# A change to a kernel

A Trainium2 kernel in raw Bass. Each change is traced through the code before it is run; then its result is given, and at the end why.

## The inputs

The reference program's inputs, by name, type and shape:

~~~text
x: float32 [16, 64, 512]
ctx_4096: float32 [16, 64, 512]
itok_BxS2_0_2047: int32 [16, 64]
L0_xattn_Wq: float32 [512, 512]
L0_xattn_Wk: float32 [512, 128]
L0_xattn_Wv: float32 [512, 128]
L0_xattn_Wo: float32 [512, 512]
L0_ffn_A_w: float32 [512, 512]
L0_ffn_B_w: float32 [512, 512]
L0_ffn_Wq_w: float32 [16, 512]
L0_ffn_keys: float32 [64, 16]
~~~

## The kernel

This version passes the check below. Parts that the changes do not touch are left out, as marked.

~~~python
import numpy as np
import concourse.bass as bass
from concourse import mybir
from contextlib import ExitStack
F32 = mybir.dt.float32
F32R = mybir.dt.float32r
I32 = mybir.dt.int32
ALU = mybir.AluOpType
ACT = mybir.ActivationFunctionType
AX = mybir.AxisListType
P = 128
BATCH = 64
D = 512
DK = D // P
HD = 16
KVH = 8
REP = 4
RAW = 2
RAW_Q = 1
# ... lines 20 to 26 stand in the diff
HALF_H = KVH // 2
ROWS = P // 2
QUAD = P // 4
KV = KVH * HD
E = 64
# ... lines 32 to 38 left out
T = TOKENS // P
# ... lines 40 to 46 left out
MAGIC = 1.5 * 2.0 ** 23
TWO_PI = 2 * np.pi
PI_A = float(np.round(TWO_PI * 2 ** 8) / 2 ** 8)
# ... lines 50 to 56 stand in the diff
            return ctx.enter_context(nc.sbuf_tensor(name, shape, dt))
        def pb(name, shape):
            return ctx.enter_context(nc.psum_tensor(name, shape, F32))
        def sem(name):
            return ctx.enter_context(nc.semaphore(name))
        x_sb = sb("x_sb", [P, XN, D])
        cT_in = sb("cT_in", [P, 2, DK, P])
        wq_sb = sb("wq_sb", [P, DK, D])
# ... lines 65 to 68 left out
        wo_hi, wo_lo = sb("wo_hi", [P, REP, D], F32R), sb("wo_lo", [P, REP, D], F32R)
# ... lines 70 to 76 left out
        wo_sb, x2, z_sb, zg = late[:], late[:, 0:2, :], late[:, 2, :], late[:, 3, :]
        with nc.sbuf_tensor("b_sb", [P, DK, D], F32) as b_sb:
            pass
        q_stack = sb("q_stack", [P, PAIRS, 2, REP * BATCH], F32R)
        warm = sb("warm", [P, D], mybir.dt.bfloat16)
        ident = sb("ident", [P, P])
# ... lines 83 to 93 left out
        ang = sb("ang", [P, T, J])
        turns = sb("turns", [P, T, J])
# ... lines 96 to 102 stand in the diff
        neg_sums = xh
        xT_raw = sb("xT_raw", [P, DK, P])
        xT_hi, xT_lo = sb("xT_hi", [P, DK, P], F32R), sb("xT_lo", [P, DK, P], F32R)
# ... lines 106 to 110 left out
        qT_hi = sb("qT_hi", [P, 2, 2, REP, BATCH], F32R)
        qT_lo = sb("qT_lo", [P, 2, 2, REP, BATCH], F32R)
# ... lines 113 to 117 left out
        eT = sb("eT", [P, PAIRS, 2, REP * BATCH])
# ... lines 119 to 132 left out
        res = sb("res", [P, D])
# ... lines 134 to 136 left out
        ps_t0, ps_t1 = ps_t[:, 0, :], ps_t[:, 1, :]
# ... lines 138 to 142 left out
        ROUTE = ps_s[:, :, 0:E]
# ... lines 144 to 149 left out
        def k_block(part, t, c, b):
            rows = slice(QUAD * c, QUAD * (c + 1))
            if t in QUADS:
                return k_pair(part, t)[rows, b].rearrange("p h k -> p (h k)")
            return part[rows, t % 2, b, 2 * (c % 2):2 * (c % 2) + 2, :].rearrange("p h k -> p (h k)")
        def mT_count(t):
            return t + 1 + sum(1 for s in STACKED if s <= t)
        def z_bank(t, half):
# ... lines 158 to 160 left out
                return ps_w1[:, 0:HALF]
            return {T - 4: ps_w0, T - 3: ps_t0, T - 2: ps_s[:, 3, :]}[t][:, 0:HALF]
# ... lines 163 to 170 stand in the diff
            return (ps_t1 if late_tile(t) else ps_s[:, 0, :])[:, 0:2 * HD].rearrange("p (h u) -> p h u", h=2)
        def x2T_of(t):
            return (x2T_hi, x2T_lo) if t < T - 1 else (xT_hi, xT_lo)
        def zT_of(t):
            return (xT_hi, xT_lo) if t == T - 2 else (zT_hi, zT_lo)
        def x2T_bank(t):
            if t == T - 3:
                return ps_w0
            return ps_t0 if t >= T - 2 or late_tile(t + 1) else ps_t1
        def y_bank(t):
            if late_tile(t):
                return ps_t0
            return ps_w1[:] if t < T - 1 else ps_s[:, 2, :]
        def qT_bank(t):
            return ps_t1 if t > LATE else ps_t0
        def xhT_bank(t):
            return ps_t1 if t == 1 or t > FIRST else ps_t0
# ... lines 188 to 194 stand in the diff
            return (ps_w0 if t < T - 2 else ps_w1)[:]
        def up_bank(half):
            return (ps_w0, ps_t0)[half][:, 0:D // 2]
        ld_pos, ld_router, ld_wo, ld_am, ld_b = (sem("ld_" + n) for n in ("pos", "router", "wo", "am", "b"))
        ld_x = [sem(f"ld_x{t}") for t in range(T)]
        ld_c = [sem(f"ld_c{t}") for t in range(T)]
# ... lines 201 to 208 stand in the diff
        v_ones = sem("v_ones")
        rope_step, cs_ok = sem("rope_step"), sem("cs_ok")
        wq_h, wq_l, wkv_h, wkv_l, wkv_l_late = (sem(n) for n in ("wq_h", "wq_l", "wkv_h", "wkv_l", "wkv_l_late"))
        wo_h, wo_l, am_h, am_l, b_h, b_l = (sem(n) for n in ("wo_h", "wo_l", "am_h", "am_l", "b_h", "b_l"))
        route_ps, route_ok = sem("route_ps"), sem("route_ok")
        stat1, rstd1_ok, shift1_ok = sem("stat1"), sem("rstd1_ok"), sem("shift1_ok")
        xh_ok, xhT_ps = sem("xh_ok"), sem("xhT_ps")
        x_raw_ok, x_hi_ok, x_lo_ok = sem("x_raw_ok"), sem("x_hi_ok"), sem("x_lo_ok")
        c_hi_ok, c_lo_ok = sem("c_hi_ok"), sem("c_lo_ok")
        kv_ps, q_ps = sem("kv_ps"), sem("q_ps")
        k_rot, v_st_ok = sem("k_rot"), sem("v_st_ok")
        q_rot, q_r_ok = sem("q_rot"), sem("q_r_ok")
        kT_ps, kT_hi_ok, kT_lo_ok = sem("kT_ps"), sem("kT_hi_ok"), sem("kT_lo_ok")
        qT_ps, qT_hi_ok, qT_lo_ok = sem("qT_ps"), sem("qT_hi_ok"), sem("qT_lo_ok")
# ... lines 223 to 227 left out
        y_ps, x2_ok, mean2_ok, x2_c_ok = sem("y_ps"), sem("x2_ok"), sem("mean2_ok"), sem("x2_c_ok")
        stat2, rstd2_ok = sem("stat2"), sem("rstd2_ok")
        x2T_ps, x2T_hi_ok, x2T_lo_ok = sem("x2T_ps"), sem("x2T_hi_ok"), sem("x2T_lo_ok")
# ... lines 231 to 239 left out
        def _(sp):
            def load_x(t):
                if t >= XN:
                    sp.wait_ge(x2_ok, t - XN + 1)
# ... lines 244 to 259 stand in the diff
                sp.dma_start(cT_in[:, t % 2], cT[t]).then_inc(ld_c[t], 16)
            def stack_sel():
                sp.wait_ge(am_l, DK)
                sp.wait_ge(sel_ok, 2)
                for s in range(2):
                    for c in range(PAIRS):
                        rows = slice(QUAD * c, QUAD * (c + 1))
                        sp.dma_start(k_stack[3 * QUAD:P, s, c].bitcast(F32),
                                     sel[rows].bitcast(F32))\
                          .then_inc(st_sel, 16)
            def stack_k(t):
                sp.wait_ge(k_bd_ok, 2 * t + 2)
                if t - 2 in STACKED:
                    sp.wait_ge(sT_ps, t - 1)
                for c in range(PAIRS):
                    rows, at = slice(QUAD * c, QUAD * (c + 1)), 2 * (c % 2)
# ... lines 276 to 282 left out
            def stack_q(t):
                sp.wait_ge(qT_lo_ok, t + 1)
                if t - 1 in STACKED:
                    sp.wait_ge(sT_ps, t)
                else:
                    sp.wait_ge(b_l, DK)
                for c in range(PAIRS):
                    rows = slice(QUAD * c, QUAD * (c + 1))
                    for n, part in enumerate((qT_hi, qT_hi, qT_lo)):
                        sp.dma_start(q_stack[QUAD * n:QUAD * (n + 1), c].bitcast(F32).rearrange("p b n -> p (b n)"),
                                     part[rows, t % 2].bitcast(F32).rearrange("p b r q -> p (b r q)")).then_inc(st_q[t], 16)
            def store(t):
                sp.wait_ge(res_ok, t + 1)
                sp.dma_start(out[t], res[:]).then_inc(stored, 16)
            load_x(0)
            for half in range(2):
                ks = slice(2 * half, 2 * half + 2)
                sp.dma_start(wkv_sb[:, ks, :], wkv[half]).then_inc(ld_wkv[half], 16)
            for k in range(DK):
                sp.dma_start(wq_sb[:, k, :], wq[k]).then_inc(ld_wq[k], 16)
            load_x(1)
            load_c(1)
            sp.dma_start(router_sb[:], router).then_inc(ld_router, 16)
            sp.dma_start(wo_sb, wo).then_inc(ld_wo, 16)
            load_x(2)
            load_c(2)
# ... lines 309 to 322 stand in the diff
            stack_sel()
            load_x(7)
            load_xT(5)
# ... lines 326 to 330 left out
            load_xT(6)
# ... lines 332 to 335 left out
            load_xT(7)
# ... lines 337 to 342 left out
            for half in range(2):
                cols = slice(D // 2 * half, D // 2 * (half + 1))
                sp.wait_ge(res_ok, T + half)
                sp.dma_start(out[T - 1][:, cols], x2_c[:, cols]).then_inc(stored, 16)
            sp.wait_ge(stored, 16 * T + 16)
        @block.gpsimd
        def _(pool):
            def split_lo(lo, raw, hi, high, low, k):
                pool.wait_ge(high, k + 1)
                pool.tensor_tensor(lo[:, k, :], raw[:, k, :], hi[:, k, :].bitcast(F32),
                                   ALU.subtract).then_inc(low, 1)
            def deviation1(t):
                pool.wait_ge(stat1, 3 * t + 3)
                if t >= 1:
                    pool.wait_ge(xh_ok, min(t, DIRECT))
                if t > DIRECT:
                    pool.wait_ge(cs_q_ok, t - DIRECT)
# ... lines 360 to 366 stand in the diff
                    pool.tensor_scalar(shift1[:], mv1[:, 0:1], rstd1[:], -1.0, ALU.mult, ALU.mult)\
                        .then_inc(shift1_ok, 1)
            def c_low(t):
                pool.wait_ge(c_hi_ok, t - RAW + 1)
                if t > RAW:
                    pool.wait_ge(kv_ps, t)
                pool.tensor_tensor(cT_lo[:], cT_in[:, t % 2], cT_hi[:].bitcast(F32), ALU.subtract)\
                    .then_inc(c_lo_ok, 1)
            def x_low(t):
                pool.wait_ge(x_hi_ok, t - RAW_Q + 1)
                pool.wait_ge(q_ps, t)
                pool.tensor_tensor(xT_lo[:], xT_raw[:], xT_hi[:].bitcast(F32), ALU.subtract).then_inc(x_lo_ok, 1)
            def rotated_q(t):
                pool.wait_ge(q_rot, 2 * t + 2)
                pool.wait_ge(qT_ps, t)
                pool.tensor_tensor(q_r[:].rearrange("p (r k d) -> p k r d", r=REP, k=KVH),
                                   q_a[:].rearrange("p (k r d) -> p k r d", r=REP, k=KVH),
                                   q_b[:].rearrange("p (k r d) -> p k r d", r=REP, k=KVH),
                                   ALU.add).then_inc(q_r_ok, 1)
# ... lines 386 to 406 left out
            def o_low(t):
                pool.wait_ge(oT_hi_ok, t + 1)
                pool.tensor_tensor(oT_lo[:], o_n[:].rearrange("p (b r q) -> p r b q", b=2, r=REP),
                                   oT_hi[:].bitcast(F32), ALU.subtract).then_inc(oT_lo_ok, 1)
# ... lines 411 to 416 left out
            def gated(t):
# ... lines 418 to 421 left out
                pool.tensor_tensor(zg.rearrange("p (e r) -> p e r", r=RANK),
                                   z_sb.rearrange("p (e r) -> p e r", r=RANK),
                                   gate[:].unsqueeze(2).broadcast_to([P, E, RANK]),
                                   ALU.mult).then_inc(zg_ok, 1)
            pool.memset(ident[:], 0.0).then_inc(mask_step, 1)
            pool.memset(head_mask[:], SCALE).then_inc(mask_step, 1)
            for j in range(J):
                f = np.float32(1.0) / np.float32(10000.0) ** np.float32(2 * j / HD)
# ... lines 430 to 435 stand in the diff
            pool.affine_select(out=head_mask[:], in_=head_mask[:], compare_op=ALU.is_ge, fill=0.0, base=0,
                               pattern=[[-HD, KVH]], channel_multiplier=1).then_inc(mask_step, 1)
# ... lines 438 to 443 left out
            pool.tensor_tensor(half_mask[:], head_mask[:, 0:HALF_H], head_mask[:, HALF_H:KVH], ALU.add)\
                .then_inc(mask_ok, 1)
            pool.wait_ge(mask_ok, 1)
            pool.tensor_tensor(pair_mask[:], half_mask[:, 0:2], half_mask[:, 2:4], ALU.add).then_inc(mask_ok, 1)
# ... lines 448 to 470 left out
            def second():
                deviation1(3)
                split_lo(wo_lo, wo_sb, wo_hi, wo_h, wo_l, 1)
                split_lo(wo_lo, wo_sb, wo_hi, wo_h, wo_l, 2)
                split_lo(wo_lo, wo_sb, wo_hi, wo_h, wo_l, 3)
# ... lines 476 to 481 left out
                k_blocks(2, 0)
                k_blocks(2, 1)
# ... lines 484 to 490 stand in the diff
                else:
                    split_lo(b_lo, b_sb, b_hi, b_h, b_l, 0)
# ... lines 493 to 535 left out
        def _(act):
            act.dma_start(pos_sb[:], pos).then_inc(ld_pos, 16)
            act.dma_start(cT_in[:, 0], cT[0]).then_inc(ld_c[0], 16)
            def split_hi(hi, raw, high, k):
                act.activation(hi[:, k, :], raw[:, k, :], ACT.Copy).then_inc(high, 1)
            def c_high(t):
                act.wait_ge(ld_c[t], 16)
                if t > RAW:
                    act.wait_ge(kv_ps, t)
                    act.wait_ge(c_lo_ok, t - RAW)
                act.activation(cT_hi[:], cT_in[:, t % 2], ACT.Copy).then_inc(c_hi_ok, 1)
            def normalise(t):
                act.wait_ge(shift1_ok, t)
                act.wait_ge(xhT_ps, t)
                act.activation(xh[:], x_sb[:, t % XN, :], ACT.Identity, scale=rstd1[:], bias=shift1[:]).then_inc(xh_ok, 1)
            def x_high(t):
                if t > RAW_Q:
                    act.wait_ge(q_ps, t)
                if t < DIRECT:
                    act.wait_ge(xhT_ps, t + 1)
                    raw = xhT_bank(t)[:].rearrange("p (k q) -> p k q", k=DK)
                else:
# ... lines 558 to 567 stand in the diff
            def values_out(t):
                act.wait_ge(kv_ps, t + 1)
                if t < FIRST:
# ... lines 571 to 619 left out
            def o_high(t):
                act.wait_ge(o_ok, t + 1)
                if t >= 1:
                    act.wait_ge(y_ps, t)
# ... lines 624 to 648 left out
            def expert_exps(t):
# ... lines 650 to 652 left out
                act.activation(e_sb[:], s_sb[:], ACT.Exp, scale=rstd2[:], bias=neg_max[:]).then_inc(e_ok, 1)
# ... lines 654 to 661 left out
            def x_raw(t):
                act.wait_ge(xhT_ps, t + 1)
                if t >= 1:
                    act.wait_ge(q_ps, t)
                act.activation(xT_raw[:], xhT_bank(t)[:].rearrange("p (k q) -> p k q", k=DK), ACT.Copy)\
                   .then_inc(x_raw_ok, 1)
            def first():
# ... lines 669 to 676 left out
                act.activation(cs[:, :, 16:24], rem[:, 2], ACT.Sin, scale=-1.0).then_inc(cs_ok, 1)
# ... lines 678 to 680 left out
                for k in range(2):
                    act.wait_ge(ld_wq[k], 16)
# ... lines 683 to 687 left out
                act.wait_ge(ld_wq[2], 16)
# ... lines 689 to 691 left out
                act.wait_ge(ld_wq[3], 16)
# ... lines 693 to 701 left out
                normalise(2)
# ... lines 703 to 708 left out
            def second():
                act.wait_ge(ld_am, 16)
                act.wait_ge(route_ok, 1)
# ... lines 712 to 718 stand in the diff
                k_high(2)
                split_hi(am_hi, am_sb, am_h, 2)
# ... lines 721 to 726 stand in the diff
                split_hi(b_hi, b_sb, b_h, 1)
                x_high(3)
# ... lines 729 to 731 left out
            def step(i):
# ... lines 733 to 738 left out
                if f >= 0:
                    z_first(f)
                    expert_exps(f)
                    z_second(f)
# ... lines 743 to 754 stand in the diff
                o_high(i)
                k_high(p)
                if f >= 0:
                    z_high(f)
                if p + 1 < T:
                    c_high(p + 1)
# ... lines 761 to 768 stand in the diff
                if i > LATE:
                    x2_high(f)
# ... lines 771 to 833 left out
        def _(dve):
            def split_lo(lo, raw, hi, high, low, k):
                dve.wait_ge(high, k + 1)
                dve.tensor_tensor(lo[:, k, :], raw[:, k, :], hi[:, k, :].bitcast(F32), ALU.subtract)\
                   .then_inc(low, 1)
            def statistics1(t):
# ... lines 840 to 842 left out
                if t >= 2:
                    dve.wait_ge(shift1_ok, min(t, DIRECT) - 1)
# ... lines 845 to 847 left out
                dve.bn_aggr(mv1[:], bn1[:]).then_inc(stat1, 1)
                dve.wait_ge(stat1, 3 * t + 2)
# ... lines 850 to 857 stand in the diff
            def table_q(at, t, n):
                return cs_q[:, at:at + HD].rearrange("p (s j) -> p s j", s=2).unsqueeze(1)\
                    .broadcast_to([P, n, 2, J])
            def rotate_k(t):
                dve.wait_ge(kv_ps, t + 1)
                if t >= FIRST:
# ... lines 864 to 872 left out
                dve.tensor_tensor(k_r[:], k_a, k_b[:], ALU.add).then_inc(k_rot, 1)
            def k_low(t):
                dve.wait_ge(kT_hi_ok, t + 1)
                if t >= 1:
                    dve.wait_ge(k_bd_ok, 2 * t)
                dve.tensor_tensor(kT_lo[:], kT_bank(t), kT_hi[:].bitcast(F32), ALU.subtract)\
                   .then_inc(kT_lo_ok, 1)
            def rotate_q(t):
                H = REP * KVH
                dve.wait_ge(q_ps, t + 1)
# ... lines 883 to 886 left out
                if t >= DIRECT:
                    dve.wait_ge(sums_ok, 1)
                    dve.wait_ge(cs_q_ok, t - DIRECT + 1)
                    dve.scalar_tensor_tensor(ps_w0[:], neg_sums[:], mv1[:, 0:1], ps_w0[:], ALU.mult, ALU.add)\
                       .then_inc(q_mean_ok, 1)
                    dve.wait_ge(q_mean_ok, t - DIRECT + 1)
                    angles = table_q
                dve.tensor_tensor(q_a[:].rearrange("p (h s j) -> p h s j", h=H, s=2), w,
                                  angles(0, t, H), ALU.mult).then_inc(q_rot, 1)
                dve.tensor_tensor(q_b[:].rearrange("p (h s j) -> p h s j", h=H, s=2), w[:, :, ::-1, :],
                                  angles(HD, t, H), ALU.mult).then_inc(q_rot, 1)
            def q_low(t):
                dve.wait_ge(qT_hi_ok, t + 1)
                dve.tensor_tensor(qT_lo[:, t % 2].rearrange("p b r q -> p r b q"),
                                  qT_bank(t)[:].rearrange("p (r b q) -> p r b q", r=REP, b=2),
                                  qT_hi[:, t % 2].bitcast(F32).rearrange("p b r q -> p r b q"),
                                  ALU.subtract).then_inc(qT_lo_ok, 1)
# ... lines 904 to 926 left out
            def m_parts(t):
                raw = neg_top_of(t).rearrange("p b h r -> p r (b h)").unsqueeze(2)\
# ... lines 929 to 936 left out
            def attend(t, meanwhile=lambda: None):
# ... lines 938 to 943 left out
                for h in range(2):
                    mm = dve.reciprocal(inv_of(t)[:, h, :], o_s[:, h, :, 1 - h, 0])
                mm.then_inc(o_step, 1)
                dve.wait_ge(o_step, n + 2)
                for h in range(2):
                    mm = dve.tensor_tensor(o_t[:, :, h, :], o_s[:, h, :, h, :],
# ... lines 950 to 955 left out
            def residual(t):
                dve.wait_ge(y_ps, t + 1)
                if t >= 3:
                    dve.wait_ge(res_ok, t - 2)
                if t >= 1:
                    dve.wait_ge(mean2_ok, t)
                dve.scalar_tensor_tensor(x2_of(t), y_bank(t), 1.0, x_sb[:, t % XN, :], ALU.mult, ALU.add,
                                         accum_out=x2_sum[:]).then_inc(x2_ok, 1)
                dve.wait_ge(x2_ok, t + 1)
                if t >= 1:
                    dve.wait_ge(x2_c_ok, t)
                dve.tensor_scalar_mul(x2_mean[:], x2_sum[:], -1.0 / D).then_inc(mean2_ok, 1)
# ... lines 968 to 976 left out
            def x2_low(t):
                hi, lo = x2T_of(t)
                dve.wait_ge(x2T_hi_ok, t + 1)
                dve.tensor_tensor(lo[:], x2T_bank(t)[:].rearrange("p (k q) -> p k q", k=DK),
                                  hi[:].bitcast(F32), ALU.subtract).then_inc(x2T_lo_ok, 1)
            def route(t, meanwhile=lambda: None):
# ... lines 983 to 1000 left out
                dve.scalar_tensor_tensor(e_top[:], s_b[:], TAKEN, e_sb[:], ALU.is_equal, ALU.mult,
                                         accum_out=e_sum[:]).then_inc(top_step, 1)
# ... lines 1003 to 1022 left out
            def result_last():
                t = T - 1
                dve.wait_ge(x2T_ps, T)
                for half in range(2):
                    cols = slice(D // 2 * half, D // 2 * (half + 1))
                    dve.wait_ge(up_ps, T + half)
                    dve.tensor_tensor(x2_c[:, cols], up_bank(half), x2_of(t)[:, cols], ALU.add).then_inc(res_ok, 1)
# ... lines 1030 to 1034 left out
            def z_low(t):
                hi, lo = zT_of(t)
                dve.wait_ge(zT_hi_ok, t + 1)
                dve.tensor_tensor(lo[:], ps_t1[:].rearrange("p (k q) -> p k q", k=DK),
                                  hi[:].bitcast(F32), ALU.subtract).then_inc(zT_lo_ok, 1)
# ... lines 1040 to 1046 stand in the diff
            def first():
                dve.memset(warm[:], 0.0).then_inc(warm_ok, 1)
                dve.wait_ge(ld_x[0], 16)
# ... lines 1050 to 1058 left out
                dve.tensor_tensor(ang[:], pos_f[:].unsqueeze(2).broadcast_to([P, T, J]),
                                  freq[:].unsqueeze(1).broadcast_to([P, T, J]), ALU.mult).then_inc(rope_step, 1)
# ... lines 1061 to 1064 left out
                dve.tensor_scalar(turns[:], turns[:], MAGIC, None, ALU.subtract).then_inc(rope_step, 1)
                dve.wait_ge(rope_step, 4)
                dve.scalar_tensor_tensor(rem[:, 0], turns[:], -PI_A, ang[:], ALU.mult, ALU.add).then_inc(rope_step, 1)
# ... lines 1068 to 1074 left out
                dve.scalar_tensor_tensor(rem[:, 2], turns[:], -PI_C, rem[:, 1], ALU.mult, ALU.add)\
# ... lines 1076 to 1084 left out
                dve.tensor_copy(sel[:].rearrange("p b (h k) -> p b h k", h=2),
                                pick_sum[:].unsqueeze(3).broadcast_to([P, 2, 2, BATCH])).then_inc(sel_ok, 1)
                split_lo(wkv_lo, wkv_sb, wkv_hi, wkv_h, wkv_l_late, 3)
# ... lines 1088 to 1093 stand in the diff
                dve.tensor_tensor(q_b[:].rearrange("p (h s j) -> p h s j", h=H, s=2), w[:, :, ::-1, :],
                                  table(HD, 0, H), ALU.mult).then_inc(q_rot, 1)
                k_low(0)
                dve.wait_ge(q_rot, 1)
                dve.tensor_tensor(w, w, table(0, 0, H), ALU.mult).then_inc(q_rot, 1)
                dve.wait_ge(q_rot, 2)
                dve.tensor_tensor(q_r[:].rearrange("p (r k d) -> p k r d", r=REP, k=KVH),
                                  ps_w0[:].rearrange("p (k r d) -> p k r d", r=REP, k=KVH),
                                  q_b[:].rearrange("p (k r d) -> p k r d", r=REP, k=KVH),
                                  ALU.add).then_inc(q_r_ok, 1)
# ... lines 1104 to 1110 left out
                k_low(1)
                rotate_q(1)
                x_low(2)
# ... lines 1114 to 1119 stand in the diff
                top(1, 1)
                m_parts(1)
                k_low(2)
                rotate_q(2)
                x_low(3)
                residual(0)
# ... lines 1126 to 1132 stand in the diff
                    x2_low(g)
                attend(i, lambda: q_low(n))
                rotate_k(p)
                top(n, 0)
# ... lines 1137 to 1151 stand in the diff
            def late_step(i):
                f, n, p = i - 2, i + 1, i + 2
# ... lines 1154 to 1163 left out
                k_low(p)
# ... lines 1165 to 1206 left out
        def _(pe):
            def product(dst, hi, lo, w_hi, w_lo, cols, chunks=range(DK)):
                for k in chunks:
                    pe.matmul(dst, hi(k), w_hi[:, k, cols], start=(k == 0), stop=False)
                    pe.matmul(dst, hi(k), w_lo[:, k, cols], start=False, stop=False)
                    mm = pe.matmul(dst, lo(k), w_hi[:, k, cols], start=False, stop=(k == DK - 1))
# ... lines 1213 to 1217 left out
            def low_part(dst, lo, w_hi, cols, chunks=range(DK)):
                for k in chunks:
                    mm = pe.matmul(dst, lo(k), w_hi[:, k, cols], start=False, stop=(k == DK - 1))
# ... lines 1221 to 1223 left out
            def turn(dst, src, n):
                for k in range(n):
                    mm = pe.transpose(dst[:, P * k:P * (k + 1)], src[:, P * k:P * (k + 1)], ident[:])
# ... lines 1227 to 1230 left out
            def turn_xh(t):
                pe.wait_ge(xh_ok, t + 1)
                turn(xhT_bank(t), xh, DK).then_inc(xhT_ps, 1)
            def kv_high(t):
# ... lines 1235 to 1238 left out
                pe.wait_ge(c_hi_ok, t - RAW + 1)
                high_part(ps_w1[:, 0:2 * KV], chunk(cT_hi), wkv_hi, wkv_lo, slice(0, 2 * KV))
            def kv_low(t):
                pe.wait_ge(c_lo_ok, t - RAW + 1)
# ... lines 1243 to 1246 left out
            def turn_k(t):
                pe.wait_ge(k_rot, 3 * t + 3)
                pe.transpose(kT_bank(t), k_r[:], ident[:]).then_inc(kT_ps, 1)
            def project_q(t, chunks):
                if t == RAW_Q:
                    pe.wait_ge(wq_l, chunks[-1] + 1)
                    pe.wait_ge(q_r_ok, 1)
                pe.wait_ge(x_hi_ok, t - RAW_Q + 1)
# ... lines 1255 to 1264 stand in the diff
                pe.wait_ge(q_r_ok, 1)
                high_part(ps_w0[:], chunk(xT_hi), wq_hi, wq_lo, slice(0, D), chunks)
            def q_low_part(t, chunks):
                pe.wait_ge(x_lo_ok, t - RAW_Q + 1)
                low_part(ps_w0[:], chunk(xT_lo), wq_hi, slice(0, D), chunks)
            def turn_q(t):
                pe.wait_ge(q_r_ok, t + 1)
                pe.wait_ge(kT_lo_ok, t + 1)
                turn(qT_bank(t), q_r, REP).then_inc(qT_ps, 1)
            def quad_scores(t):
                pe.wait_ge(qT_hi_ok, t + 1)
                pe.wait_ge(qT_lo_ok, t + 1)
                pe.wait_ge(k_bd_ok, 2 * t + 2)
                pe.wait_ge(exp_ok, 4 * t)
                for b in range(2):
                    for rp in range(2):
                        for n, (q, k) in enumerate(((qT_hi, k_bd_hi), (qT_hi, k_bd_lo), (qT_lo, k_bd_hi))):
                            for c in range(PAIRS):
                                rows = slice(QUAD * c, QUAD * (c + 1))
                                at = 2 * P * b + P * rp
                                mm = pe.matmul(ps_s[:, c, at:at + P],
# ... lines 1286 to 1288 left out
                mm.then_inc(s_ps, 2)
            def scores(t, b):
                pe.wait_ge(qT_hi_ok, t + 1)
                pe.wait_ge(qT_lo_ok, t + 1)
# ... lines 1293 to 1298 left out
                for rp in range(2):
                    for n, (q, k) in enumerate(((qT_hi, k_bd_hi), (qT_hi, k_bd_lo), (qT_lo, k_bd_hi))):
                        for half in range(2):
                            rows = slice(ROWS * half, ROWS * (half + 1))
                            mm = pe.matmul(ps_s[:, 2 * (1 - b) + half, 2 * P * rp:2 * P * (rp + 1)],
# ... lines 1304 to 1306 left out
                mm.then_inc(s_ps, 1)
            def turn_m(t):
                pe.wait_ge(m_lo_ok, t + 1)
                for rp in range(2):
                    mm = pe.transpose(mT_bank(t)[:, P * rp:P * (rp + 1)],
                                      m_split[:, rp].bitcast(F32).rearrange("p c j n -> p (c j n)"), ident[:])
                mm.then_inc(m_ps, 1)
            def stacked_scores(t):
# ... lines 1315 to 1317 left out
                for b in range(2):
                    for c in range(PAIRS):
                        if b == 0 and c in (0, PAIRS - 1):
                            pe.wait_ge(mT_ok, mT_count(t) - (c == 0))
                        mm = pe.matmul(ps_s[:, c, 2 * P * b:2 * P * (b + 1)], k_stack[:, t % 2, c, b, :],
                                       q_stack[:, c, b, :], start=True, stop=True)
                mm.then_inc(sT_ps, 1)
            def turned_scores(t):
# ... lines 1326 to 1329 left out
                for b in range(2):
                    for n, (k, q) in enumerate(((k_bd_hi, qT_hi), (k_bd_lo, qT_hi), (k_bd_hi, qT_lo))):
                        for c in range(PAIRS):
                            rows = slice(QUAD * c, QUAD * (c + 1))
# ... lines 1334 to 1337 left out
                    for c in range(PAIRS):
                        rows = slice(QUAD * c, QUAD * (c + 1))
                        mm = pe.matmul(ps_s[:, c, 2 * P * b:2 * P * (b + 1)], sel[rows, b, :],
                                       mT[rows].rearrange("p r q -> p (r q)"), start=False, stop=True)
                mm.then_inc(sT_ps, 1)
            def values(t):
                pe.wait_ge(exp_ok, 4 * t + 4)
                pe.wait_ge(v_bd_ok, 4 * t + 4)
                for b in range(2):
                    for c in range(PAIRS):
                        for h in range(2):
                            rows = slice(ROWS * h, ROWS * (h + 1))
                            mm = pe.matmul(o_bank(t)[QUAD * c:QUAD * (c + 1), h, 2 * P * b:2 * P * (b + 1)],
                                           v_bd[rows, t % 2, b, c, :], eT[rows, c, b, :], start=True, stop=True)
                mm.then_inc(o_ps, 1)
            def out_high(t):
                if t == 0:
                    pe.wait_ge(wo_l, REP)
                pe.wait_ge(oT_hi_ok, t + 1)
                high_part(y_bank(t), lambda k: oT_hi[:, k].rearrange("p b q -> p (b q)"), wo_hi, wo_lo, slice(0, D))
            def out_low_part(t, chunks):
                pe.wait_ge(oT_lo_ok, t + 1)
                return low_part(y_bank(t), lambda k: oT_lo[:, k].rearrange("p b q -> p (b q)"), wo_hi, slice(0, D),
                                chunks)
            def out_low(t):
                out_low_part(t, range(DK)).then_inc(y_ps, 1)
            def project_out(t):
                out_high(t)
                out_low(t)
# ... lines 1367 to 1384 left out
            def turn_zg(t):
                pe.wait_ge(zg_ok, t + 1 if t < T - 1 else T + 1)
                turn(ps_t1, zg, DK).then_inc(zT_ps, 1)
# ... lines 1388 to 1395 left out
            def raw_kv(t, chunks=range(DK)):
# ... lines 1397 to 1399 left out
                for k in chunks:
                    mm = pe.matmul(ps_w1[:, 0:2 * KV], cT_in[:, t % 2, k, :], wkv_sb[:, k, :],
# ... lines 1402 to 1406 left out
            def first():
# ... lines 1408 to 1415 left out
                for k in range(DK):
                    pe.wait_ge(ld_wq[k], 16)
                    mm = raw_q(0, k)
                mm.then_inc(q_ps, 1)
# ... lines 1420 to 1425 left out
                for k in range(DK):
                    rows = slice(QUAD * k, QUAD * (k + 1))
                    mm = pe.matmul(ROUTE[:, k, :], router_sb[rows, 0:P], router_sb[rows, P:P + E], start=True, stop=True)
                mm.then_inc(route_ps, 1)
# ... lines 1430 to 1436 left out
                project_q(1, [2, 3]).then_inc(q_ps, 1)
                pe.wait_ge(qT_lo_ok, 1)
                turn_xh(2)
                turn_m(0)
                kv_high(2)
            def second():
# ... lines 1443 to 1445 left out
                pe.wait_ge(q_rot, 4)
                project_q(2, [0, 1])
# ... lines 1448 to 1459 stand in the diff
                turn_m(1)
                out_low_part(0, [2, 3]).then_inc(y_ps, 1)
            def step(i):
                f, g, n, p = i - 2, i - 1, i + 1, i + 2
                turned_scores(i)
                if f >= 0:
# ... lines 1466 to 1469 left out
                    else:
                        pe.wait_ge(q_rot, 2 * p)
# ... lines 1472 to 1475 left out
                else:
                    pe.wait_ge(q_rot, 2 * p)
# ... lines 1478 to 1491 left out
                if f >= 0:
                    pe.wait_ge(x2T_lo_ok, i)
                    turn_zg(f)
                    turn_k(p)
                project_q(p, [3]).then_inc(q_ps, 1)
# ... lines 1497 to 1513 stand in the diff
                pe.wait_ge(x2_ok, i)
                pe.wait_ge(kT_lo_ok, n + 1)
# ... lines 1516 to 1518 left out
                pe.wait_ge(qT_lo_ok, n + 1)
                pe.wait_ge(x2T_lo_ok, f + 1)
# ... lines 1521 to 1524 left out
                project_q(p, [2, 3]).then_inc(q_ps, 1)
                pe.wait_ge(z_ok, 2 * f + 2)
                project_kv(p)
                out_high(i)
# ... lines 1529 to 1532 left out
                pe.wait_ge(q_rot, 2 * p + 2)
# ... lines 1534 to 1540 left out
            def last():
# ... lines 1542 to 1547 left out
                pe.wait_ge(q_rot, 2 * T)
                project_down(z, 1)
                pe.wait_ge(qT_lo_ok, T)
                pe.wait_ge(x2T_lo_ok, z + 1)
# ... lines 1552 to 1578 left out
                pe.wait_ge(x2T_lo_ok, m + 1)
# ... lines 1580 to 1594 left out
                pe.wait_ge(x2T_lo_ok, T)
# ... lines 1596 to 1608 left out
def kernel(x, ctx_4096, itok_BxS2_0_2047, L0_xattn_Wq, L0_xattn_Wk, L0_xattn_Wv, L0_xattn_Wo,
# ... lines 1610 to 1612 left out
    def rows(w):
        return w.reshape(DK, P, -1).transpose(1, 0, 2)
# ... lines 1615 to 1618 left out
    def quarters(w, keys):
        a = np.zeros((DK, QUAD, P + E), w.dtype)
# ... lines 1621 to 1623 left out
    x, c = np.asarray(x), np.asarray(ctx_4096)
    wo = np.asarray(L0_xattn_Wo).reshape(KVH, REP, HD, D).transpose(0, 2, 1, 3).reshape(KV, REP, D)
    arrays = {
        "x": x.reshape(T, P, D),
        "xT": turned(x.reshape(TOKENS, D)),
# ... lines 1629 to 1635 stand in the diff
        "router": quarters(np.asarray(L0_ffn_Wq_w), np.asarray(L0_ffn_keys)),
        "bT": rows(np.asarray(L0_ffn_B_w).T),
    }
    arrays = {n: np.ascontiguousarray(a) for n, a in arrays.items()}
# ... lines 1640 to 1643 left out
    build(nc, *ins, out)
    r = run_bass_kernel_spmd(nc, [arrays], core_ids=[0])
    return r.results[0]["out"].reshape(16, BATCH, D)
~~~

## The check

Each version is built for the chip and then run in the instruction-level simulator with its race detector on. The run must end, and the outputs must be finite and agree with the reference within bounds. A version can fail by a data race, a semaphore race, a deadlock, NaN or inf, wrong values, a read of memory that it has not written, or a refusal by the build. The simulator fills memory that was never written with NaN and refuses most reads of bytes that still belong to an earlier tile. The race detector takes semaphore waits and drains, with what follows from them, as order. Queue order serves between TensorE's matmuls and transposes, except in the row-tile case below; on another engine it does not order a compute instruction's write after an earlier compute instruction's read, whatever the distance. It also counts as data races, when nothing orders them, two engines on one PSUM bank and 32-partition quadrant, reads included; two matmuls from different row tiles of one tiling mode into one bank and quadrant; and two Pool instructions in which different Q7 cores both read or both write the same 16 partitions, the cores being counted from each operand's start partition. A wait on an engine's compute instruction covers its earlier compute instructions. Most reads of SBUF or PSUM bytes last written under another tensor's name are refused, padding included.

## Change 1, to the kernel above

~~~diff
--- before.py
+++ after.py
@@ -20,7 +20,7 @@
 FIRST = 3
 STACKED = (3, 4, 5, 6)
 QUADS = (4, 5, 6, 7)
-DIRECT = 4
+DIRECT = 3
 LATE = 3
 XN = 6
 PAIRS = KVH // 2
@@ -50,7 +50,7 @@
 PI_B = float(np.round((TWO_PI - PI_A) * 2 ** 20) / 2 ** 20)
 PI_C = float(np.float32(TWO_PI - PI_A - PI_B))
 PI_LOW = float(np.nextafter(np.float32(np.pi), np.float32(0)))
-def build(nc, x, xT, cT, pos, wq, wqT, wkv, wo, aT, router, bT, out):
+def build(nc, x, xT, cT, pos, wq, wkv, wo, aT, router, bT, out):
     ctx = ExitStack()
     with ctx:
         def sb(name, shape, dt=F32):
@@ -96,7 +96,7 @@
         rem = sb("rem", [P, 3, T, J])
         abs_r = sb("abs_r", [P, T, J])
         cs, cs_q = sb("cs", [P, T, 2 * HD]), sb("cs_q", [P, 2 * HD])
-        sums = sb("sums", [P, DK])
+        neg_ones = sb("neg_ones", [P, P])
         bn1, mv1, ve1 = sb("bn1", [P, 6]), sb("mv1", [P, 2]), sb("ve1", [P, 1])
         rstd1, shift1 = sb("rstd1", [P, 1]), sb("shift1", [P, 1])
         xh = sb("xh", [P, D])
@@ -163,8 +163,6 @@
         def x2_of(t):
             return (x2[:, 0, :], x2[:, 1, :], wq_sb[:, 0, :])[t % 3]
         SUMS = ps_t1[:]
-        def wqT_of(k):
-            return (xT_raw[:].rearrange("p k q -> p (k q)"), res[:], z_sb, zg)[k]
         def inv_of(t):
             if t >= T - 2:
                 return inv_late[:]
@@ -188,7 +186,7 @@
         def kT_bank(t):
             if t > LATE + 1:
                 return ps_w1[:, 3 * P:4 * P]
-            return (ps_t1 if t < FIRST else ps_t0)[:, 0:P]
+            return (ps_t1 if t < FIRST - 1 else ps_t0)[:, 0:P]
         def mT_bank(t):
             return ps_s[:, 3, 0:2 * P]
         def up_of(t):
@@ -201,8 +199,7 @@
         ld_wq = [sem(f"ld_wq{k}") for k in range(DK)]
         ld_xT = {t: sem(f"ld_xT{t}") for t in range(DIRECT, T)}
         ld_wkv = [sem(f"ld_wkv{half}") for half in range(2)]
-        wq_sum_ok, sums_ps, sums_ok = (sem(n) for n in ("wq_sum_ok", "sums_ps", "sums_ok"))
-        ld_wqT = [sem(f"ld_wqT{k}") for k in range(DK)]
+        ones_ok, wq_added, sums_ps, sums_ok = (sem(n) for n in ("ones_ok", "wq_added", "sums_ps", "sums_ok"))
         cs_q_ok, q_mean_ok = sem("cs_q_ok"), sem("q_mean_ok")
         warm_ok, ident_ok, mask_ok, pick_ok = sem("warm_ok"), sem("ident_ok"), sem("mask_ok"), sem("pick_ok")
         sel_ok, const_ok, mask_step = sem("sel_ok"), sem("const_ok"), sem("mask_step")
@@ -244,16 +241,10 @@
                 sp.dma_start(x_sb[:, t % XN, :], x[t]).then_inc(ld_x[t], 16)
             def load_xT(t):
                 if t == DIRECT:
-                    sp.wait_ge(wq_sum_ok, 1)
+                    sp.wait_ge(q_ps, 1)
                 else:
                     sp.wait_ge(x_lo_ok, t - RAW_Q)
                 sp.dma_start(xT_raw[:], xT[t]).then_inc(ld_xT[t], 16)
-            def load_wqT(k):
-                if k == 0:
-                    sp.wait_ge(q_ps, RAW)
-                elif k == 2:
-                    sp.wait_ge(wo_l, REP)
-                sp.dma_start(wqT_of(k), wqT[:, k, :]).then_inc(ld_wqT[k], 16)
             def load_c(t):
                 if t >= 2:
                     sp.wait_ge(kv_ps, t - 1)
@@ -309,14 +300,11 @@
             sp.dma_start(am_sb[:, :, E:AM], aT).then_inc(ld_am, 16)
             load_x(3)
             load_c(3)
+            load_xT(3)
             sp.dma_start(b_sb[:], bT).then_inc(ld_b, 16)
             load_x(4)
             load_x(5)
-            load_wqT(0)
-            load_wqT(1)
             load_c(4)
-            load_wqT(2)
-            load_wqT(3)
             load_x(6)
             load_xT(4)
             load_c(5)
@@ -360,7 +348,8 @@
                 pool.tensor_tensor(rstd1[:], ve1[:], neg_half[:], ALU.pow).then_inc(rstd1_ok, 1)
                 if t >= DIRECT:
                     pool.wait_ge(rstd1_ok, t + 1)
-                    pool.wait_ge(q_rot, 2 * t)
+                    if t > DIRECT:
+                        pool.wait_ge(q_rot, 2 * t)
                     pool.tensor_scalar(cs_q[:], cs[:, t, :], rstd1[:], None, ALU.mult).then_inc(cs_q_ok, 1)
                 elif t >= 1:
                     pool.wait_ge(rstd1_ok, t + 1)
@@ -430,6 +419,7 @@
                 pool.memset(freq[:, j:j + 1], float(f)).then_inc(const_ok, 1)
             pool.memset(half_pi[:], float(np.pi / 2)).then_inc(const_ok, 1)
             pool.memset(neg_half[:], -0.5).then_inc(const_ok, 1)
+            pool.memset(neg_ones[:], -1.0).then_inc(ones_ok, 1)
             pool.wait_ge(mask_step, 2)
             pool.affine_select(out=ident[:], in_=ident[:], compare_op=ALU.not_equal, fill=1.0, base=0,
                                pattern=[[-1, P]], channel_multiplier=1).then_inc(ident_ok, 1)
@@ -484,7 +474,7 @@
                 split_lo(am_lo, am_sb, am_hi, am_h, am_l, 3)
             def step(i):
                 f, n, p = i - 2, i + 1, i + 2
-                if p >= DIRECT:
+                if p > FIRST:
                     deviation1(p)
                 if f >= 0:
                     gated(f)
@@ -558,10 +548,6 @@
                     act.wait_ge(ld_xT[t], 16)
                     raw = xT_raw[:]
                 act.activation(xT_hi[:], raw, ACT.Copy).then_inc(x_hi_ok, 1)
-            def wq_sum(k):
-                act.wait_ge(ld_wqT[k], 16)
-                act.activation(wqT_of(k), wqT_of(k), ACT.Identity, scale=-1.0, accum_out=sums[:, k:k + 1])\
-                   .then_inc(wq_sum_ok, 1)
             def sums_out():
                 act.wait_ge(sums_ps, 1)
                 act.activation(neg_sums[:], SUMS, ACT.Copy).then_inc(sums_ok, 1)
@@ -712,7 +698,6 @@
                 for c in range(PAIRS):
                     exps(0, c)
                 q_high(1)
-                normalise(3)
                 split_hi(am_hi, am_sb, am_h, 0)
                 split_hi(am_hi, am_sb, am_h, 1)
                 values_out(2)
@@ -721,6 +706,7 @@
                 split_hi(am_hi, am_sb, am_h, 3)
                 o_high(0)
                 value_blocks(2)
+                sums_out()
                 c_high(3)
                 act.wait_ge(ld_b, 16)
                 split_hi(b_hi, b_sb, b_h, 0)
@@ -743,12 +729,7 @@
                     x2_high(g)
                 else:
                     x2_centre(g)
-                    wq_sum(0)
-                    wq_sum(1)
                 q_high(n)
-                if f < 0:
-                    wq_sum(2)
-                    wq_sum(3)
                 values_out(p)
                 if f < 0:
                     x2_high(g)
@@ -761,8 +742,6 @@
                     x_high(p + 1)
                 value_blocks(p)
                 m_out(n)
-                if f < 0:
-                    sums_out()
                 x2_centre(i)
             def late_step(i):
                 f, g, n, p = i - 2, i - 1, i + 1, i + 2
@@ -850,8 +829,15 @@
                 dve.tensor_scalar_add(ve1[:], mv1[:, 1:2], EPS).then_inc(stat1, 1)
             def x_low(t):
                 dve.wait_ge(x_hi_ok, t - RAW_Q + 1)
-                dve.tensor_tensor(xT_lo[:], xhT_bank(t)[:].rearrange("p (k q) -> p k q", k=DK),
-                                  xT_hi[:].bitcast(F32), ALU.subtract).then_inc(x_lo_ok, 1)
+                raw = xhT_bank(t)[:].rearrange("p (k q) -> p k q", k=DK) if t < DIRECT else xT_raw[:]
+                dve.tensor_tensor(xT_lo[:], raw, xT_hi[:].bitcast(F32), ALU.subtract).then_inc(x_lo_ok, 1)
+            def add_wq(n):
+                for k in (n, n - 1) if n == 1 else (n,):
+                    dve.wait_ge(ld_wq[k], 16)
+                if n > 1:
+                    dve.wait_ge(wq_added, n - 1)
+                dve.tensor_tensor(res[:], wq_sb[:, 0, :] if n == 1 else res[:], wq_sb[:, n, :], ALU.add)\
+                   .then_inc(wq_added, 1)
             def table(at, t, n):
                 return cs[:, t, at:at + HD].rearrange("p (s j) -> p s j", s=2).unsqueeze(1)\
                     .broadcast_to([P, n, 2, J])
@@ -1040,7 +1026,7 @@
             def result(t):
                 dve.wait_ge(up_ps, t + 1)
                 if t == 0:
-                    dve.wait_ge(wq_sum_ok, 2)
+                    dve.wait_ge(sums_ps, 1)
                 else:
                     dve.wait_ge(stored, 16 * t)
                 dve.tensor_tensor(res[:], up_of(t), x2_of(t), ALU.add).then_inc(res_ok, 1)
@@ -1088,6 +1074,7 @@
                 dve.wait_ge(cs_ok, 4)
                 rotate_k(0)
                 statistics1(1)
+                add_wq(1)
                 dve.wait_ge(q_ps, 1)
                 H = REP * KVH
                 w = ps_w0[:].rearrange("p (h s j) -> p h s j", h=H, s=2)
@@ -1114,6 +1101,8 @@
                 statistics1(3)
             def second():
                 rotate_k(2)
+                add_wq(2)
+                add_wq(3)
                 q_low(1)
                 attend(0)
                 top(1, 0)
@@ -1126,7 +1115,7 @@
                 statistics2(0)
             def step(i):
                 f, g, n, p = i - 2, i - 1, i + 1, i + 2
-                if p >= DIRECT:
+                if p > FIRST:
                     statistics1(p)
                 if f >= 0:
                     route(f)
@@ -1137,15 +1126,17 @@
                 if f >= 0:
                     rotate_q(p)
                 top(n, 1)
-                k_low(p)
                 if f < 0:
                     m_parts(n)
+                    k_low(p)
+                    residual(i)
                     x2_low(g)
                     rotate_q(p)
                 else:
+                    k_low(p)
                     m_parts(n)
                     z_low(f)
-                residual(i)
+                    residual(i)
                 statistics2(i)
                 if f >= 0:
                     result(f)
@@ -1255,10 +1246,9 @@
                 pe.wait_ge(x_lo_ok, t - RAW_Q + 1)
                 return product(ps_w0[:], chunk(xT_hi), chunk(xT_lo), wq_hi, wq_lo, slice(0, D), chunks)
             def sum_columns():
-                pe.wait_ge(wq_sum_ok, DK)
-                for k in range(DK):
-                    mm = pe.transpose(SUMS[:, P * k:P * (k + 1)], sums[:, k:k + 1].broadcast_to([P, P]), ident[:])
-                mm.then_inc(sums_ps, 1)
+                pe.wait_ge(ones_ok, 1)
+                pe.wait_ge(wq_added, DK - 1)
+                pe.matmul(SUMS, neg_ones[:], res[:], start=True, stop=True).then_inc(sums_ps, 1)
             def q_high_part(t, chunks):
                 pe.wait_ge(wq_l, chunks[-1] + 1)
                 pe.wait_ge(x_hi_ok, t - RAW_Q + 1)
@@ -1448,12 +1438,12 @@
                 turn_q(1)
                 values(0)
                 project_q(2, [2])
+                pe.wait_ge(qT_lo_ok, 2)
                 turn_k(2)
                 project_q(2, [3]).then_inc(q_ps, 1)
-                pe.wait_ge(qT_lo_ok, 2)
-                turn_xh(3)
                 scores(1, 0)
                 scores(1, 1)
+                sum_columns()
                 pe.wait_ge(v_st_ok, 3)
                 out_high(0)
                 out_low_part(0, [0, 1])
@@ -1497,17 +1487,18 @@
                 if f < 0:
                     turn_k(p)
                 pe.wait_ge(v_st_ok, p + 1)
-                project_out(i)
+                out_high(i)
                 if f >= 0:
+                    out_low(i)
                     pe.wait_ge(q_rot, 2 * p + 2)
                     up_high(f)
-                turn_m(n)
-                if f >= 0:
+                    turn_m(n)
                     up_low(f)
                     turn_q(p)
                 else:
-                    pe.wait_ge(x2T_lo_ok, i)
-                    sum_columns()
+                    out_low_part(i, [0, 1])
+                    turn_m(n)
+                    out_low_part(i, [2, 3]).then_inc(y_ps, 1)
             def late_step(i):
                 f, g, n, p = i - 2, i - 1, i + 1, i + 2
                 turned_scores(i)
@@ -1629,7 +1620,6 @@
         "cT": turned(c.reshape(TOKENS, D)),
         "pos": np.asarray(itok_BxS2_0_2047).reshape(T, P).T,
         "wq": np.asarray(L0_xattn_Wq).reshape(DK, P, D),
-        "wqT": rows(np.asarray(L0_xattn_Wq).T),
         "wkv": halves(np.concatenate([np.asarray(L0_xattn_Wk), np.asarray(L0_xattn_Wv)], axis=1)),
         "wo": wo,
         "aT": rows(np.asarray(L0_ffn_A_w).T),
~~~

### Trace

1. Hunks in order.
- DIRECT 4→3: tile 3 joins the raw-xT path; the ld_xT keys gain 3.
- wqT leaves build, arrays, semaphores and loads. `sums` (16 B) becomes `neg_ones` (512 B).
- kT_bank(2) moves from ps_t1 to ps_t0.
- load_xT(3) added, waiting q_ps 1. load_wqT(0..3) removed with their waits on q_ps 2 and wo_l.
- Pool: deviation1 skips the q_rot wait at t=3; new memset; step guard is p > FIRST.
- Scalar: wq_sum, normalise(3) removed; sums_out moves from step(1) to second.
- Vector: x_low picks its source; add_wq(1..3) writes res; result(0) waits sums_ps; step(1) runs m_parts, k_low, residual, x2_low, rotate_q.
- - Tensor: sum_columns is one matmul into ps_t1, in second after scores(1, 1); turn_xh(3) gone; the qT_lo_ok 2 wait moves before turn_k(2); step(1) puts turn_m(2) inside the output product and drops the x2T_lo_ok wait.

2. DIRECT and xT_raw. x_raw(0) writes xT_raw and raw_q(0,k) reads it; the last one increments q_ps to 1. load_xT(3) waits q_ps 1, so the write follows the reads. x_high(3) takes the else branch with `act.wait_ge(ld_xT[t], 16)`, after q_ps 3. x_low(3) on Vector waits x_hi_ok 3 and now reads xT_raw. load_xT(4) waits x_lo_ok 3, from x_low(1), (2), (3), and x_low(3) follows x_high(3). Both readers are covered.

3. Is xT_lo free at x_low(3)? x_high(3) waited q_ps 3, so project_q(2) is finished, and x_hi_ok passes that on.

4. Statistics of tile 3. statistics1(3) waits shift1_ok min(3,3)-1 = 2, made by tiles 1 and 2. deviation1(3) waits stat1 12 and xh_ok 3; normalisations 0, 1, 2 give 3, so removing normalise(3) starves nothing printed. It then reads `cs[:, t, :]` on Pool with no cs_ok wait. stat1 12 comes from Vector after its `dve.wait_ge(cs_ok, 4)`, which orders the read after the table writes.

5. Is cs_q safe? The first write is tile 3's, with no earlier reader. deviation1(4) waits cs_q_ok 1 and q_rot 8; each tile gives two q_rot, so 8 means rotate_q(3) finished. mv1 must survive until rotate_q(3). statistics1(4) runs in step(2), because p > FIRST excludes 3, and rotate_q(3) in step(1) already waited cs_q_ok 1 and q_mean_ok 1. That also orders Pool's ve1 read before the rewrite.

6. Sum values. add_wq(1) waits ld_wq[1] and ld_wq[0], res = wq0 + wq1. add_wq(2) waits wq_added 1, add_wq(3) waits 2; the total is 3 = DK - 1. The matmul with lhsT of -1.0 gives, on every partition, minus the column sum of Wq. rotate_q adds neg_sums times the mean to ps_w0, which is the centring term. Contraction 128, output 512 fp32 columns, one bank: legal, start=True. neg_ones is written before ones_ok; res is written entirely under its own name.

7. Who else touches res? The Vector write in result(0) waits sums_ps 1, so the matmul has read it. wq_sb[:, 0, :] becomes x2_of(2) later; add_wq(2) has waited on the only sum that reads chunk 0.

8. Bank ps_t1 for SUMS. Earlier holder kT(1): turn_q(1) waited kT_lo_ok 2, itself after kT_hi_ok 2. kT(2) is no longer there and xhT(1) is older, consumed before project_q(1). Next known holder is x2T(0). x2_centre(0) is in Scalar's step(1), after sums_out, so the wait for centred data covers sums_out; the exact line is left out. neg_sums is xh: turn_xh(2) is earlier on Tensor than sum_columns, so sums_ps 1 covers that reader too.

9. Bank ps_t0 for kT(2). It held qT(1). `pe.wait_ge(qT_lo_ok, 2)` stands before turn_k(2); q_low(1) follows q_high(1), so both reads are finished. k_low(2) follows kT_hi_ok 3. turn_q(2), back into ps_t0, waits kT_lo_ok 3. No overlap remains.

10. Can second() lock up? Tensor waits for q_low(1); on Vector that follows rotate_k(2) and add_wq(2), (3), whose DMAs depend on nothing later. Scalar's sums_out waits for the matmul behind scores(1,1), which needs attention of tile 0 and q/k of tile 1, all earlier work in the printed order. After the matmul Tensor waits v_st_ok 3; values_out(2) precedes sums_out on Scalar. SP: load_xT(3) needs q_ps 1 only, ahead of the b load.

11. step(1), i=1: f=-1, g=0, n=2, p=3. Vector's residual(1) waits y_ps 2. Tensor reaches it after turn_k(3), out_high(1), chunks 0 and 1, turn_m(2), chunks 2 and 3. turn_m(2) needs m_lo_ok 3, from m_parts(2), which now precedes residual(1). It writes ps_s bank 3 while y is in ps_w1. No cycle there.

12. Does moving residual(1) before rotate_q(3) form a cycle through Pool? out_low needs oT_lo_ok 2 from o_low(1). rotated_q(3) needs q_rot 8, now after residual(1). Should Pool issue rotated_q(3) before o_low(1), it would lock. Pool's step order is in left-out lines. It stays unverified.

13. residual(1) now precedes x2_low(0), and Tensor's x2T_lo_ok 1 wait is gone. Could x2T(1) overwrite ps_t1 while x2_low(0) reads it? The centring chain through mean2_ok 2 no longer covers that read. But rotate_q(3) follows x2_low(0) on Vector. Any wait for q_rot 8 or q_r_ok 4 covers it, and project_q(4) and turn_q(3) both need such a wait. Tile 0's down product also needs x2T_lo. The order of x2T(1)'s turn against these is left out.

14. x2_sum and x2_mean: residual(1) waits mean2_ok 1 and x2_c_ok 1, as its body prints. Scalar's x2_centre(0) comes early in step(1), before anything that needs residual(1).

15. Remainder. The dict order x, xT, cT, pos, wq, wkv, wo, aT, router, bT matches build. Semaphores: five out, three in. SBUF grows by 496 B, total not formable. z_sb and zg lose an early DMA write only; their later writers follow y_ps 1, itself after wo_l.

16. Weighing. No certain fault appears. The riskiest new access is turn_k(2) into ps_t0, closed by `pe.wait_ge(qT_lo_ok, 2)`. The remaining risk is the reordered step(1): a Pool-order cycle first, an x2T(1) overwrite second, both resting on unseen lines. The forecast is a pass.

Verdict before the run: it passes the check (chance of passing: 82 in 100).

### Result

The version passed the check. It also gave the right result on a Trainium2 chip.

## Why change 1 passed

A near version failed with a data race:

~~~text
RaceCondition: Single-core race (core 0)
WRITE(rstd1) without proper synchronization with prior op READ(rstd1) which is Pool instruction #47, but this WRITE is only synchronized with Pool instructions through #46.
Prior Instruction I-312 :  PL TensorScalarPtr wait:S[rstd1_ok]>=4 out=[dt.float32@cs_q_set:[[32, 128], [1, 32]]] in=[dt.float32@cs_set+96:[[256, 128], [1, 32]], dt.float32@rstd1_set:[[1, 128], [1, 1]]] op0=AluOpType.mult reverse0=False op1=AluOpType.bypass reverse1=False apply_transpose=False is_tensor_scalar_addr=False is_scalar_tensor_tensor=False is_tensor_tensor_scan=False negate_second_output=False  update:S[cs_q_ok]++1
[cut]
~~~

From that version to this one:

~~~diff
--- before.py
+++ after.py
@@ -475,5 +475,5 @@
             def step(i):
                 f, n, p = i - 2, i + 1, i + 2
-                if p >= DIRECT:
+                if p > FIRST:
                     deviation1(p)
                 if f >= 0:
@@ -1116,5 +1116,5 @@
             def step(i):
                 f, g, n, p = i - 2, i - 1, i + 1, i + 2
-                if p >= DIRECT:
+                if p > FIRST:
                     statistics1(p)
                 if f >= 0:
~~~

`DIRECT = 3` lowers the bound, but tile 3's statistics still come from the printed `statistics1(3)` in Vector's `first` and `deviation1(3)` in Pool's `second`. Both `step` bodies must therefore begin at tile 4.

The line that keeps this is `if p > FIRST:`, with `FIRST = 3`. In step(1), p = 3 and nothing is repeated. The near version kept `if p >= DIRECT:`, true at p = 3, so both engines did tile 3 twice.

Its message fits. The prior read is the Pool `cs_q` multiply waiting `rstd1_ok` >= 4, which is tile 3. The write of `rstd1` is likely the `pool.tensor_tensor(rstd1[:], ve1[:], neg_half[:], ALU.pow)` of the repeated `deviation1(3)`. That call waits `stat1` 12 and `xh_ok` 3, and its guard `if t > DIRECT:` skips the `cs_q_ok` wait, so nothing covers the read, Pool instruction #47.

The deciding rule comes from the check and the message: Pool queue order does not order a write after an earlier read. Here the next write is tile 4's, after `pool.wait_ge(cs_q_ok, t - DIRECT)` with value 1, which the tile-3 multiply supplies. In the kernel before the change, `DIRECT` was 4, so `p >= DIRECT` and `p > FIRST` agreed.

The trace in hindsight. The forecast was right. Step 5 comes closest to the real place: it notes that "p > FIRST excludes 3" and that `deviation1(4)` waits `cs_q_ok` 1. Recounted, `q_rot` 8 is two for each of tiles 0 to 3. It applies these to `cs_q`, `mv1` and `ve1`, and never examines the overwrite of `rstd1` after the `cs_q` multiply, which is what the near version broke. Step 16 ranks `turn_k(2)` as the riskiest access instead.

Steps 8, 12 and 13 rested on left-out lines. The run settles the Pool-order cycle of step 12 and the x2T(1) overwrite of step 13: neither was reported in the simulator, and the chip run gave the right result.

To carry over. When a constant such as `DIRECT` is lowered, evaluate each guard that uses it at the newly included index, and check whether an unrolled prologue already does that tile. On Pool, check that before each rewrite of a scalar operand there is a wait that covers its last reader or, where that reader is on Pool too, an explicit drain.
